# A change to a kernel

A Trainium2 kernel in raw Bass. Each change is traced through the code before it is run; then its result is given, and at the end why.

## The inputs

The reference program's inputs, by name, type and shape:

~~~text
L0_attn_a_x: float32 [4, 256, 512]
L0_attn_a_w_qkv: float32 [768, 512]
L0_attn_a_b_qkv: float32 [768]
L0_attn_a_w_o: float32 [512, 512]
L0_attn_a_b_o: float32 [512]
L0_attn_b_norm_w: float32 [512]
L0_attn_b_in_proj_w: float32 [18560, 512]
L0_attn_b_conv_w: float32 [10240, 4]
L0_attn_b_conv_b: float32 [10240]
L0_attn_b_dt_bias: float32 [128]
L0_attn_b_A_log: float32 [128]
L0_attn_b_Dp: float32 [128]
L0_attn_b_gnorm_w: float32 [8192]
L0_attn_b_out_proj_w: float32 [512, 8192]
L0_ffn_W_gate: float32 [1376, 512]
L0_ffn_W_up: float32 [1376, 512]
L0_ffn_W_down: float32 [512, 1376]
L1_attn_b_Wq: float32 [512, 512]
L1_attn_b_Wk: float32 [512, 512]
L1_attn_b_Wv: float32 [512, 512]
L1_attn_b_Wo: float32 [512, 512]
L1_ffn_gate_q: int32 [1376, 512]
L1_ffn_gate_scale: float32 [1376]
L1_ffn_gate_A: float32 [512, 32]
L1_ffn_gate_B: float32 [32, 1376]
L1_ffn_up_q: int32 [1376, 512]
L1_ffn_up_scale: float32 [1376]
L1_ffn_up_A: float32 [512, 32]
L1_ffn_up_B: float32 [32, 1376]
L1_ffn_down_q: int32 [512, 1376]
L1_ffn_down_scale: float32 [512]
L1_ffn_down_A: float32 [1376, 32]
L1_ffn_down_B: float32 [32, 512]
~~~

## The kernel

This version passes the check below. Parts that the changes do not touch are left out, as marked.

~~~python
from contextlib import ExitStack
import numpy as np
import concourse.bass as bass
from concourse import mybir
F32 = mybir.dt.float32
F32R = mybir.dt.float32r
BF16 = mybir.dt.bfloat16
I32 = mybir.dt.int32
ALU = mybir.AluOpType
ACT = mybir.ActivationFunctionType
AX = mybir.AxisListType
P = 128
BATCH, SEQ, D = 4, 256, 512
TOK = BATCH * SEQ
NT = TOK // P
KD = D // P
BT = SEQ // P
HALF = 512
# ... lines 19 to 26 left out
MH, MP, MG, MN, TAPS = 128, 64, 8, 128, 4
D_INNER = MH * MP
GF = D_INNER // MG
GM = GF // P
GH = MH // MG
STEPS = 2 * GM
NCOL = (GM + 2) * (TAPS + 1) + 2 * GM
# ... lines 34 to 36 left out
class Core:
    def __init__(self, nc, ctx):
# ... lines 39 to 45 left out
        sem = lambda name: ctx.enter_context(nc.semaphore(name))
# ... lines 47 to 83 left out
def norm_phase(nc, core, name, add=False, rms_col=None, whole=None):
# ... lines 85 to 87 left out
    with ExitStack() as ctx:
# ... lines 89 to 100 left out
        def evac(eng, half, f):
            out = high[:, f, half * HALF:(half + 1) * HALF]
            src = ps[:, half, f, :]
            if eng is nc.scalar:
                return eng.activation(out, src, ACT.Copy, scale=1.0 if wcol is None else wcol[:, f:f + 1])
# ... lines 106 to 108 left out
        def low_part(half, f):
            tok = slice(half * HALF, (half + 1) * HALF)
            src, hi, out = ps[:, half, f, :], core.xh[:, f, tok], core.xl[:, f, tok]
            if wcol is None:
                nc.vector.tensor_tensor(out, src, hi, ALU.subtract)
            else:
                nc.vector.scalar_tensor_tensor(out=out, in0=src, scalar=wcol[:, f:f + 1], in1=hi, op0=ALU.mult,
                                               op1=ALU.subtract)
# ... lines 117 to 121 left out
        def _(dve):
# ... lines 123 to 126 left out
            with dve.Fori(0, NT) as t:
                dve.bn_stats(st[:, t, :], core.x[:, t, :]).then_inc(s["stats"], 1)
            dve.wait_ge(s["stats"], NT * (run + 1))
            dve.tensor_tensor(DIFF, st[:, :, 1], st[:, :, 4], ALU.subtract)
# ... lines 131 to 144 left out
            for t in range(NT):
                ins = dve.tensor_scalar(xn[:, t, :], core.x[:, t, :], MEAN[:, t:t + 1], RSTD[:, t:t + 1],
                                        ALU.subtract, ALU.mult)
# ... lines 148 to 190 left out
    core.ln_links = links[0]
    core.ln_std += n_std
def slice_steps(eng, half, body):
    for f in range(2):
        body(f, FT * half + f, (half * FT + f) % 2)
    with eng.Fori(0, (FT - 2) // 2) as i:
# ... lines 197 to 204 left out
def ffn_phase(nc, core, name, w_gu, w_down):
    LAST = 2 * FT
    with ExitStack() as ctx:
# ... lines 208 to 221 left out
        (gu_high, gu_low, d_high, d_low, gate_ready, up_ready, silu_done, h_ready, h_high, h_low, down_done,
         acc_added) = (sem(n) for n in ("gu_high", "gu_low", "d_high", "d_low", "gate_ready", "up_ready", "silu_done",
# ... lines 224 to 237 left out
        def _(pe):
            for half in range(2):
                tok = slice(half * HALF, (half + 1) * HALF)
                def gate_up(step, slot):
                    pe.wait_ge(gu_low, step + 1)
                    for w, ready, used in ((0, gate_ready, silu_done), (1, up_ready, h_ready)):
# ... lines 244 to 249 left out
                def down(step, slot, first, last):
                    pe.wait_ge(d_low, step + 1)
                    if first and half:
                        pe.wait_ge(acc_added, 4)
                    pe.wait_ge(h_high, step + 1)
                    for t in range(4):
                        hi = hT_h[:, slot, t * P:(t + 1) * P]
                        pe.matmul(acc[:, t, :], hi, wd_h[:, slot, :], start=first, stop=False, skip_group_check=True)
# ... lines 258 to 270 left out
        def _(act):
            def silu_and_round(step, slot):
                act.wait_ge(gate_ready, step + 1)
# ... lines 274 to 277 left out
                act.activation(hT_h[:, slot, :], hT[:, slot, :], ACT.Copy).then_inc(h_high, 1)
            def work(f, step, slot):
# ... lines 280 to 282 left out
                act.activation(wgu_h[:, slot], wgu[:, slot], ACT.Copy).then_inc(gu_high, 1)
# ... lines 284 to 288 left out
                act.activation(wd_h[:, slot], wd[:, slot], ACT.Copy).then_inc(d_high, 1)
# ... lines 290 to 293 left out
        def _(pool):
            def rests(f, step, slot):
                pool.wait_ge(gu_high, step + 1)
                pool.tensor_tensor(wgu_l[:, slot], wgu[:, slot], wgu_h[:, slot], ALU.subtract).then_inc(gu_low, 1)
                pool.wait_ge(d_high, step + 1)
                pool.tensor_tensor(wd_l[:, slot], wd[:, slot], wd_h[:, slot], ALU.subtract).then_inc(d_low, 1)
# ... lines 300 to 302 left out
        def _(dve):
            def product(step, slot):
# ... lines 305 to 310 left out
                dve.tensor_tensor(hT_l[:, slot, :], hT[:, slot, :], hT_h[:, slot, :],
                                  ALU.subtract).then_inc(h_low, 1)
# ... lines 313 to 318 left out
def quant_ffn_phase(nc, core, name, w_gu, w_down, small):
    LAST = 2 * FT
    with ExitStack() as ctx:
# ... lines 322 to 340 left out
        gate = sb("gate", [P, HALF])
# ... lines 342 to 353 left out
        (small_loaded, scaled, lowx_ready, lowx_kept, gu_ready, d_ready, b_copied, gate_ready, up_ready,
         low_ready, low_kept, gate_kept, up_kept, silu_done, h_ready, h_high, h_low, down_done, lowh_kept, acc_scaled, rank_ready,
         x_added, acc_added) = (
            sem(n) for n in ("small_loaded", "scaled", "lowx_ready", "lowx_kept", "gu_ready",
                             "d_ready", "b_copied", "gate_ready", "up_ready", "low_ready", "low_kept", "gate_kept", "up_kept", "silu_done",
# ... lines 359 to 377 left out
        def _(pe):
# ... lines 379 to 390 left out
            for half in range(2):
# ... lines 392 to 403 left out
                def down(step, slot, first, last):
                    pe.wait_ge(d_ready, step + 1)
                    pe.wait_ge(h_ready, step + 1)
                    if first and half:
                        pe.wait_ge(acc_added, 4)
                    pe.matmul(ps_lowh[0:RANK, :], da_slot[:, slot, :], hT[:, slot, :], start=first, stop=last,
                              skip_group_check=True)
                    pe.wait_ge(h_high, step + 1)
                    for t in range(4):
                        pe.matmul(acc[:, t, :], hT_h[:, slot, t * P:(t + 1) * P], cd[:, slot, :], start=first,
# ... lines 414 to 419 left out
                def both(f, step, slot):
                    pe.wait_ge(gu_ready, step + 1)
                    pe.wait_ge(b_copied, step + 1)
                    codes_and_low(0, step, slot, gate_ready, gate_kept)
# ... lines 424 to 434 left out
        def _(act):
            for n in range(4):
                half, w = n // 2, n % 2
                act.wait_ge(lowx_ready, n + 1)
                act.activation(lowx[:, w, half * HALF:(half + 1) * HALF], (ps_low, ps_lowh)[w][0:RANK, :], ACT.Copy,
                               scale=LR_SCALE).then_inc(lowx_kept, 1)
            def copy_b(f, slot):
                act.activation(b_slot[:, slot, :, :], low_b[:, :, bass.ts(f, P)], ACT.Copy).then_inc(b_copied, 1)
            def keep_low(w, step):
# ... lines 444 to 446 left out
                act.activation(low[:, w, :], ps_low[:], ACT.Copy).then_inc(low_kept, 1)
            def round_h(step, slot):
                act.wait_ge(h_ready, step + 1)
                act.activation(hT_h[:, slot, :], hT[:, slot, :], ACT.Copy).then_inc(h_high, 1)
            def work(f, step, slot):
# ... lines 452 to 460 left out
                act.activation(sil[:], gate[:], ACT.Silu).then_inc(silu_done, 1)
# ... lines 462 to 467 left out
            def keep_lowh(half):
                act.wait_ge(down_done, FT * (half + 1))
                act.activation(lowh[:], ps_lowh[0:RANK, :], ACT.Copy, scale=LR_SCALE).then_inc(lowh_kept, 1)
# ... lines 471 to 476 left out
        def _(pool):
            pool.tensor_tensor(whole_x[:, :, HALF:], core.xh[:, :, HALF:], core.xl[:, :, HALF:],
                               ALU.add).then_inc(whole_ready[1], 1)
            def hidden(step, slot):
# ... lines 481 to 486 left out
                pool.tensor_tensor(hT_l[:, slot, :], hT[:, slot, :], hT_h[:, slot, :],
                                   ALU.subtract).then_inc(h_low, 1)
# ... lines 489 to 491 left out
        def _(dve):
# ... lines 493 to 503 left out
            def keep_gate(f, step):
                dve.wait_ge(gate_ready, step + 1)
                if not early(step, 1):
                    dve.wait_ge(silu_done, step)
                scale_and_add(0, f, step, gate).then_inc(gate_kept, 1)
# ... lines 509 to 545 left out
def across_batch_phase(nc, core, xT):
    B2 = BATCH * BATCH
    with ExitStack() as ctx:
# ... lines 549 to 563 left out
        def _(dve):
# ... lines 565 to 581 left out
            dve.tensor_tensor(ex[:], rows, mx[:].unsqueeze(2).broadcast_to((P, KD * BATCH, BATCH)),
                              ALU.subtract).then_inc(max_done, 1)
# ... lines 584 to 611 left out
def attention_phase(nc, core, name, w_qkv, w_o, kv_heads, causal, b_qkv=None, b_o=None):
# ... lines 613 to 626 left out
    with ExitStack() as ctx:
# ... lines 628 to 656 left out
        (w_loaded, xb_ready, piece_ready, piece_kept, v_ready, rotated, roped_ready, turned, qT_ready, k_dve, k_act,
         scores_ready, max_ready, probs_ready, pT_ready, pT_kept, pv_done, rec_ready, o_ready, oT_ready, oT_kept,
         out_ready, x_added, biased, tri_made) = (
            sem(n) for n in ("w_loaded", "xb_ready", "piece_ready", "piece_kept", "v_ready", "rotated",
# ... lines 661 to 668 left out
        def batches(eng, body):
            with eng.Fori(0, BATCH - 1) as b:
                body(b, False)
            body(BATCH - 1, True)
        def first(bn):
# ... lines 674 to 680 left out
        def _(sp):
            sp.dma_start(wq[:], w_qkv).then_inc(w_loaded, 16)
            sp.dma_start(wo[:], w_o).then_inc(w_loaded, 16)
            if bq is not None:
                sp.dma_start(bq[:], b_qkv.partition_broadcast(P)).then_inc(w_loaded, 16)
                sp.dma_start(bo[:], b_o.partition_broadcast(P)).then_inc(w_loaded, 16)
        @block.tensor
        def _(pe):
            def project(bn, i):
                t, at, width = pieces[i]
                if i == 0:
                    pe.wait_ge(xb_ready, bn + 1)
                    if not first(bn):
# ... lines 694 to 701 left out
            def turn(bn):
                pe.wait_ge(roped_ready, 2 * bn + 2)
                if not first(bn):
# ... lines 705 to 725 left out
            pe.wait_ge(w_loaded, 16 * n_small)
# ... lines 727 to 791 left out
        def _(dve):
            def keep_piece(bn, i):
                t, at, width = pieces[i]
                dve.wait_ge(piece_ready, N_PIECES * bn + i + 1)
                if i == 0 and not first(bn):
# ... lines 797 to 824 left out
            dve.wait_ge(w_loaded, 16 * n_small)
# ... lines 826 to 861 left out
        def _(pool):
            pool.sem_inc(x_added, X0)
            pool.wait_ge(w_loaded, 16 * n_small)
            def prepare(bn):
                if not first(bn):
# ... lines 867 to 869 left out
                if first(bn) and bo is not None:
# ... lines 871 to 873 left out
                for t in range(BT):
                    pool.wait_ge(piece_kept, N_PIECES * bn + N_PIECES // BT * (t + 1))
                    if t or not first(bn):
# ... lines 877 to 891 left out
            with pool.Fori(1, BATCH) as bn:
                prepare(bn)
        @block.scalar
        def _(act):
            def keep_piece(bn, i):
                t, at, width = pieces[i]
                act.wait_ge(piece_ready, N_PIECES * bn + i + 1)
                act.activation(raw[:, t, at:at + width], ps_x[:, 0:width], ACT.Copy).then_inc(piece_kept, 1)
            def keep_queries(bn):
                act.wait_ge(turned, 2 * bn + 1)
                act.activation(qT[:], ps_qT, ACT.Copy, scale=1.0 / float(HD) ** 0.5).then_inc(qT_ready, 1)
            def mask_keys_and_keep_values(bn):
                act.wait_ge(turned, 2 * bn + 2)
                act.activation(v[:], raw[:, :, D + KW:], ACT.Copy).then_inc(v_ready, 1)
                if kv_t > BANKS_K:
                    for g in range(HPT):
                        ins = act.activation(kT[:, BANKS_K:, g, :], ps_kT[:, BANKS_K:kv_t, :], ACT.Copy,
                                             scale=core.consts[:, C_HM + g:C_HM + g + 1])
                    ins.then_inc(k_act, 1)
            def keep_sums(b, t):
                act.wait_ge(oT_ready, 2 * b + t + 1)
                act.activation(oT[:], ps_x[:, :].rearrange("p (c q) -> p c q", q=P), ACT.Copy).then_inc(oT_kept, 1)
# ... lines 914 to 940 left out
def dt_phase(nc, core, mem, dram):
    with ExitStack() as ctx:
# ... lines 943 to 945 left out
        w_h, w_l = (sb(n, [P, KD, MH], F32R) for n in ("w_h", "w_l"))
# ... lines 947 to 953 left out
        expd, w_high, w_low = (sem(n) for n in ("expd", "w_high", "w_low"))
        block = ctx.enter_context(nc.Block())
        @block.sync
        def _(sp):
            sp.dma_start(w[:], dram["m_wdt"]).then_inc(loaded, 16)
            sp.dma_start(col[:, 0:1], dram["m_dtb"]).then_inc(loaded, 16)
            sp.dma_start(col[:, 1:2], dram["m_alog"]).then_inc(loaded, 16)
            sp.dma_start(mem.cols[:], dram["m_cols"]).then_inc(loaded, 16)
            sp.wait_ge(loaded, 64)
        @block.tensor
        def _(pe):
            pe.wait_ge(w_low, 1)
            for half in range(2):
                tok = slice(half * HALF, (half + 1) * HALF)
                for k in range(KD):
                    ins = split_product(pe, ps[:, half, :], w_h[:, k, :], w_l[:, k, :], core.xh[:, k, tok],
# ... lines 970 to 976 left out
        def _(act):
            act.wait_ge(loaded, 64)
            act.activation(w_h[:], w[:], ACT.Copy).then_inc(w_high, 1)
# ... lines 980 to 987 left out
        def _(dve):
# ... lines 989 to 993 left out
            dve.wait_ge(w_high, 1)
            dve.tensor_tensor(w_l[:], w[:], w_h[:], ALU.subtract).then_inc(w_low, 1)
# ... lines 996 to 1007 left out
            dve.tensor_tensor(mem.dec_l[:], dec[:], mem.dec_h[:], ALU.subtract)
            link(dve.memset(mem.start[:], 0.0))
            for b in range(2):
                dve.tensor_copy(mem.start[:, b * SEQ:b * SEQ + P], core.ident)
            dve.memset(mem.ones[:], 1.0)
            dve.wait_ge(turned, 1)
            dve.tensor_copy(mem.dt[:], ps_t[:])
def mix_phase(nc, core, mem, dram):
    with ExitStack() as ctx:
        sb = lambda n, shape, dt=F32: ctx.enter_context(nc.sbuf_tensor("mx_" + n, shape, dt))
        pb = lambda n, shape: ctx.enter_context(nc.psum_tensor("mx_" + n, shape, F32))
        sem = phase_semaphores(nc, ctx, "mx_")
        w = sb("w", [P, 2, 2, KD, P])
        w_h, w_l = (sb(n, [P, 2, 2, KD, P], F32R) for n in ("w_h", "w_l"))
        wout_h, wout_l = (sb(n, [P, GM, D], F32R) for n in ("wout_h", "wout_l"))
        yw_h, yw_l = (sb(n, [P, 2, 2, P], F32R) for n in ("yw_h", "yw_l"))
        cols = sb("cols", [P, NCOL])
        sel = sb("sel", [P, 2, 2, P], F32R)
        cacc = sb("cacc", [P, 2, HALF])
        G = sb("G", [P, BATCH, SEQ + P])
        hidT = sb("hidT", [P, 2, HALF])
        gateT = sb("gateT", [P, 2, HALF])
        hid = sb("hid", [P, 2, 4, P])
        L = sb("L", [P, 2, 2 * SEQ + 2 * P])
        M = sb("M", [P, 2, 2, 2 * SEQ + 2 * P])
        yg = sb("yg", [P, 2, HALF])
        yw = sb("yw", [P, GM, TOK])
        sqsum = sb("sqsum", [P, TOK])
        rms = sb("rms", [P, 3, NT])
        ps_hid = [pb(f"ps_hid{i}", [P, HALF]) for i in range(2)]
        ps_gate, ps_turn, ps_y, ps_misc = (pb(n, [P, HALF]) for n in ("ps_gate", "ps_turn", "ps_y", "ps_misc"))
        ps_dec = [pb(f"ps_dec{i}", [P, HALF]) for i in range(2)]
        flat_M = M[:, :, :, :].rearrange("p a b n -> p (a b n)")
        bT, cT = flat_M[:, 0:TOK], flat_M[:, TOK:2 * TOK]
        w_loaded = [sem(f"w_loaded{i}") for i in range(2)]
        AHEAD = {"conv_done": 2, "scanned": 2, "m_ready": 2, "gate_kept": 1, "gate_ready": 3, "values_kept": 1,
                 "y2_done": 2, "yg_done": 2, "yw_done": 2, "sq_added": 2, "out_added": 2, "out_ready": 1,
                 "g_ready": 4, "hidT_ready": 2, "sq_ready": 2, "w_low": 1}
        plain = ("w_high sel_ready part_high part_low part_used cols_ready hid_ready tap_done conv_chain g_kept turned dec_ready "
                 "y_ready sum_ready var_ready std_ready chain").split()
        s = {n: sem(n) for n in [*plain, *AHEAD]}
        block = ctx.enter_context(nc.Block())
        CONVS = STEPS + 4
        PAIRS = GM // 2
        SPLITS = 1 + GM + PAIRS
        LOADS = (SPLITS // 2, SPLITS - SPLITS // 2)
        UNITS = NT * PAIRS
        T1 = TAPS + 1
        def done(name, count):
            return AHEAD.get(name, 0) + count
        def col(i):
            return cols[:, i:i + 1]
        def column(i):
            return cols[:, bass.ds(i, 1)]
        def group_steps(eng, body):
            for q in range(4):
                body(q // 2, q, q)
            with eng.Fori(1, STEPS // 4 - 1) as i:
                for q in range(4):
                    body(2 * i + q // 2, 4 * i + q, q)
            for q in range(4):
                body(GM - 2 + q // 2, STEPS - 4 + q, q)
        def is_first(step):
            return isinstance(step, int) and step == 0
        def is_last(step):
# ... lines 1073 to 1089 stand in the diff
                def project(ps, slot, which, half):
                    tok = slice(half * HALF, (half + 1) * HALF)
                    for k in range(KD):
                        ins = split_product(pe, ps[:], w_h[:, slot, which, k, :], w_l[:, slot, which, k, :],
                                            core.xh[:, k, tok], core.xl[:, k, tok], k == 0, k == KD - 1)
                    return ins
                pe.wait_ge(s["w_low"], done("w_low", SPLITS * g + 1))
                for n in range(4):
                    pe.wait_ge(s["conv_done"], done("conv_done", CONVS * g + n - 1))
                    project(ps_hid[n % 2], 1, n // 2, n % 2).then_inc(s["hid_ready"], 1)
                def values_and_gate(tile, step, q):
                    half, slot = q % 2, q // 2
                    if half == 0:
                        pe.wait_ge(s["w_low"], done("w_low", SPLITS * g + tile + 2))
                    pe.wait_ge(s["conv_done"], done("conv_done", CONVS * g + 4 + step - 1))
                    project(ps_hid[half], slot, 0, half).then_inc(s["hid_ready"], 1)
                    pe.wait_ge(s["gate_kept"], done("gate_kept", STEPS * g + step))
                    project(ps_gate, slot, 1, half).then_inc(s["gate_ready"], 1)
                def decays(tile, step, q):
                    half = q % 2
                    if half == 0:
                        pe.wait_ge(s["sel_ready"], GM * g + tile + 1)
                    tok = slice(half * HALF, (half + 1) * HALF)
                    for hh in range(2):
                        pe.wait_ge(s["scanned"], done("scanned", 2 * (STEPS * g + step - 1) + hh + 1))
                        pe.matmul(ps_dec[hh][:], sel[:, q // 2, hh, :], mem.dec_h[:, tok], start=True, stop=False)
                        ins = pe.matmul(ps_dec[hh][:], sel[:, q // 2, hh, :], mem.dec_l[:, tok], start=False,
                                        stop=True)
                        ins.then_inc(s["dec_ready"], 1)
                def turn_values(step, q):
                    half = q % 2
                    pe.wait_ge(s["hidT_ready"], done("hidT_ready", CONVS * g + 4 + step + 1))
                    pe.wait_ge(s["values_kept"], done("values_kept", STEPS * g + step))
                    for t in range(4):
                        ins = pe.transpose(ps_turn[:, t * P:(t + 1) * P], hidT[:, half, t * P:(t + 1) * P],
                                           core.ident)
                    ins.then_inc(s["turned"], 1)
                def sums(step, q):
                    half = q % 2
                    pe.wait_ge(s["m_ready"], done("m_ready", 2 * (STEPS * g + step) + 2))
                    pe.wait_ge(s["values_kept"], done("values_kept", STEPS * g + step + 1))
                    pe.wait_ge(s["y2_done"], done("y2_done", STEPS * g + step))
                    for hh in range(2):
                        rows = slice(hh * MP, (hh + 1) * MP)
                        for b in range(2):
                            pe.matmul(ps_y[rows, b * SEQ:(b + 1) * SEQ], hid[:, half, 2 * b, rows],
                                      M[:, half, hh, b * SEQ:(b + 1) * SEQ], start=True, stop=False)
                            ins = pe.matmul(ps_y[rows, b * SEQ + P:(b + 1) * SEQ], hid[:, half, 2 * b + 1, rows],
                                            M[:, half, hh, 2 * SEQ + b * P:2 * SEQ + (b + 1) * P],
                                            start=False, stop=True)
                    ins.then_inc(s["y_ready"], 1)
                values_and_gate(0, 0, 0)
                pe.wait_ge(s["cols_ready"], g + 1)
                decays(0, 0, 0)
                pe.wait_ge(s["hidT_ready"], done("hidT_ready", CONVS * g + 4))
                pe.wait_ge(s["out_added"], done("out_added", NT * g))
                for b in range(BATCH):
                    if b >= 2:
                        pe.wait_ge(s["g_kept"], BATCH * g + b - 1)
                    ps = (ps_misc, ps_turn)[b % 2]
                    pe.matmul(ps[:, 0:SEQ], bT[:, b * SEQ:b * SEQ + P], cT[:, b * SEQ:(b + 1) * SEQ],
                              start=True, stop=True)
                    pe.matmul(ps[:, SEQ:SEQ + P], bT[:, b * SEQ + P:(b + 1) * SEQ],
                              cT[:, b * SEQ + P:(b + 1) * SEQ], start=True, stop=True).then_inc(s["g_ready"], 1)
                pe.wait_ge(s["g_kept"], BATCH * (g + 1))
                def step_of(tile, step, q):
                    if not is_first(step):
                        sums(step - 1, (q + 3) % 4)
                    turn_values(step, q)
                    if not is_last(step):
                        nxt = (tile if q % 2 == 0 else tile + 1, step + 1, (q + 1) % 4)
                        values_and_gate(*nxt)
                        decays(*nxt)
                group_steps(pe, step_of)
                sums(STEPS - 1, 3)
                pe.wait_ge(s["sq_added"], done("sq_added", STEPS * (g + 1)))
                pe.wait_ge(s["y2_done"], done("y2_done", STEPS * (g + 1)))
                for t in range(NT):
                    ins = pe.matmul(ps_y[:, t:t + 1], sqsum[:, t * P:(t + 1) * P], mem.ones[:], start=True, stop=True)
                ins.then_inc(s["sum_ready"], 1)
                for u in range(UNITS):
                    t, j = u // PAIRS, u % PAIRS
                    if j == 0:
                        pe.wait_ge(s["out_added"], done("out_added", NT * g + t - 1))
                    pe.wait_ge(s["part_low"], UNITS * g + u + 1)
                    if t == 0:
                        pe.wait_ge(s["w_low"], done("w_low", SPLITS * g + 1 + GM + j + 1))
                    ps = (ps_misc, ps_turn)[t % 2]
                    for m in range(2):
                        ins = split_product(pe, ps[:], yw_h[:, u % 2, m, :], yw_l[:, u % 2, m, :],
                                            wout_h[:, 2 * j + m, :], wout_l[:, 2 * j + m, :],
                                            j == 0 and m == 0, j == PAIRS - 1 and m == 1)
# ... lines 1182 to 1194 stand in the diff
                    act.wait_ge(s["hidT_ready"], done("hidT_ready", CONVS * g + unit - 1))
                    act.activation(cacc[:, half, :], ps_hid[half][:], ACT.Identity, scale=col(T1 * tile + TAPS - 1),
                                   bias=col(T1 * tile + TAPS)).then_inc(s["tap_done"], 1)
                def silu_of_conv(out, unit, half):
                    act.wait_ge(s["conv_done"], done("conv_done", CONVS * g + unit + 1))
                    act.activation(out, cacc[:, half, :], ACT.Silu).then_inc(s["hidT_ready"], 1)
                for n in range(4):
                    first_tap(GM + n // 2, n, n % 2)
                    if n:
                        m = n - 1
                        silu_of_conv((bT, cT)[m // 2][:, (m % 2) * HALF:(m % 2 + 1) * HALF], m, m % 2)
                silu_of_conv(cT[:, HALF:], 3, 1)
                def round_pair(j):
                    act.wait_ge(w_loaded[j % 2], 16 * (LOADS[j % 2] * g + (GM // 2 + j % 2) + j // 2 + 1))
                    act.wait_ge(s["out_ready"], done("out_ready", NT * g))
                    act.activation(wout_h[:, 2 * j:2 * j + 2, :], w[:, j % 2].rearrange("p a k n -> p a (k n)"),
                                   ACT.Copy).then_inc(s["w_high"], 1)
                def unit_used(u):
                    t, j = u // PAIRS, u % PAIRS
                    if j == PAIRS - 1:
                        act.wait_ge(s["out_ready"], done("out_ready", NT * g + t + 1))
                    else:
                        act.wait_ge(s["part_used"], (UNITS - NT) * g + (PAIRS - 1) * t + j + 1)
                def round_unit(u):
                    t, j = u // PAIRS, u % PAIRS
                    if u < 2:
                        act.wait_ge(s["yw_done"], done("yw_done", STEPS * (g + 1)))
                    else:
                        unit_used(u - 2)
                    act.activation(yw_h[:, u % 2], yw[:, 2 * j:2 * j + 2, t * P:(t + 1) * P],
                                   ACT.Copy).then_inc(s["part_high"], 1)
                def weigh_and_square(tile, step, q):
                    half = q % 2
                    act.wait_ge(s["yg_done"], done("yg_done", STEPS * g + step + 1))
                    act.activation(yw[:, tile, half * HALF:(half + 1) * HALF], yg[:, half, :], ACT.Copy,
                                   scale=col(T1 * (GM + 2) + GM + tile)).then_inc(s["yw_done"], 1)
                    act.wait_ge(s["yw_done"], done("yw_done", STEPS * g + step + 1))
                    act.activation(yg[:, half, :], yg[:, half, :], ACT.Square).then_inc(s["sq_ready"], 1)
                def step_of(tile, step, q):
                    half = q % 2
                    first_tap(tile, 4 + step, half)
                    if is_first(step):
                        for b in range(BATCH):
                            act.wait_ge(s["g_ready"], done("g_ready", BATCH * g + b + 1))
                            act.activation(G[:, b, :], (ps_misc, ps_turn)[b % 2][:, 0:SEQ + P],
                                           ACT.Copy).then_inc(s["g_kept"], 1)
                    act.wait_ge(s["gate_ready"], done("gate_ready", STEPS * g + step + 1))
                    act.wait_ge(s["yg_done"], done("yg_done", STEPS * g + step - 1))
                    act.activation(gateT[:, half, :], ps_gate[:], ACT.Silu).then_inc(s["gate_kept"], 1)
# ... lines 1244 to 1250 stand in the diff
                    step_of(step // 2, step, step % 4)
# ... lines 1252 to 1273 stand in the diff
                    pool.wait_ge(s["w_high"], SPLITS * g + 1 + GM + j + 1)
                    pool.tensor_tensor(wout_l[:, 2 * j:2 * j + 2, :], w[:, j % 2].rearrange("p a k n -> p a (k n)"),
                                       wout_h[:, 2 * j:2 * j + 2, :], ALU.subtract).then_inc(s["w_low"], 1)
                def add_squares(step, q):
                    half = q % 2
                    total = sqsum[:, half * HALF:(half + 1) * HALF]
                    pool.wait_ge(s["sq_ready"], done("sq_ready", STEPS * g + step + 1))
                    pool.wait_ge(s["sq_added"], done("sq_added", STEPS * g + step - 1))
                    pool.tensor_tensor(total, total, yg[:, half, :], ALU.add).then_inc(s["sq_added"], 1)
                def step_of(tile, step, q):
                    half = q % 2
                    for hh in range(2):
                        pool.wait_ge(s["scanned"], done("scanned", 2 * (STEPS * g + step) + hh + 1))
                        for lo, n, g0 in ((0, SEQ, 0), (2 * SEQ, P, SEQ)):
                            ins = pool.tensor_tensor(
                                M[:, half, hh, lo:lo + 2 * n].rearrange("p (b i) -> p b i", b=2),
                                L[:, hh, lo:lo + 2 * n].rearrange("p (b i) -> p b i", b=2),
# ... lines 1291 to 1297 stand in the diff
                        rest_of_pair(step - (STEPS - PAIRS + 1))
# ... lines 1299 to 1304 stand in the diff
                def pick_heads(tile, slot):
                    dve.tensor_copy(sel[:, slot], core.consts[:, bass.ds(C_ID + GH * g + 2 * tile, 2)].unsqueeze(
                        2).broadcast_to((P, 2, P))).then_inc(s["sel_ready"], 1)
                pick_heads(0, 0)
                dve.tensor_copy(cols[:], mem.cols[:, g, :])
                dve.memset(sqsum[:], 0.0).then_inc(s["cols_ready"], 1)
                dve.wait_ge(s["cols_ready"], g + 1)
                def conv(tile, unit, half):
                    pick = col if isinstance(tile, int) else column
                    acc = cacc[:, half, :].rearrange("p (b s) -> p b s", b=2)
                    src = ps_hid[half][:, :].rearrange("p (b s) -> p b s", b=2)
                    dve.wait_ge(s["tap_done"], CONVS * g + unit + 1)
                    for back in range(1, TAPS):
                        if back > 1:
                            dve.wait_ge(s["conv_chain"], 2 * (CONVS * g + unit) + back - 1)
                        ins = dve.scalar_tensor_tensor(
                            out=acc[:, :, back:], in0=src[:, :, 0:SEQ - back], scalar=pick(T1 * tile + TAPS - 1 - back),
                            in1=acc[:, :, back:], op0=ALU.mult, op1=ALU.add)
                        ins.then_inc(s["conv_chain" if back < TAPS - 1 else "conv_done"], 1)
                for n in range(4):
                    conv(GM + n // 2, n, n % 2)
                def scans(step, q):
                    for hh in range(2):
                        dve.wait_ge(s["dec_ready"], 2 * (STEPS * g + step) + hh + 1)
                        dve.wait_ge(s["m_ready"], done("m_ready", 2 * (STEPS * g + step - 1) + hh + 1))
                        dve.tensor_tensor_scan(L[:, hh, 0:2 * SEQ], ps_dec[hh][:], mem.start[:], 0.0,
                                               ALU.mult, ALU.add)
                        for b in range(2):
                            ins = dve.tensor_tensor_scan(L[:, hh, 2 * SEQ + b * P:2 * SEQ + (b + 1) * P],
                                                         ps_dec[hh][:, b * SEQ + P:(b + 1) * SEQ], core.ident, 0.0,
                                                         ALU.mult, ALU.add)
                        ins.then_inc(s["scanned"], 1)
                def gated(tile, step, q):
                    half = q % 2
                    pick = col if isinstance(tile, int) else column
                    dve.wait_ge(s["y_ready"], STEPS * g + step + 1)
                    dve.wait_ge(s["sq_added"], done("sq_added", STEPS * g + step - 1))
                    dve.scalar_tensor_tensor(out=yg[:, half, :], in0=hidT[:, half, :], scalar=pick(T1 * (GM + 2) + tile),
                                             in1=ps_y[:], op0=ALU.mult, op1=ALU.add).then_inc(s["y2_done"], 1)
                    dve.wait_ge(s["y2_done"], done("y2_done", STEPS * g + step + 1))
                    dve.wait_ge(s["gate_kept"], done("gate_kept", STEPS * g + step + 1))
                    dve.tensor_tensor(yg[:, half, :], yg[:, half, :], gateT[:, half, :], ALU.mult).then_inc(s["yg_done"], 1)
                def keep_values(tile, step, q):
                    half = q % 2
                    dve.wait_ge(s["turned"], STEPS * g + step + 1)
                    dts = mem.dt[:, 4 * half:4 * half + 4, bass.ds(GH * g + 2 * tile, 2)]
                    dve.tensor_tensor(hid[:, half].rearrange("p t (h d) -> p t h d", h=2),
                                      ps_turn[:, :].rearrange("p (t h d) -> p t h d", t=4, h=2),
                                      dts.unsqueeze(3).broadcast_to((P, 4, 2, MP)), ALU.mult).then_inc(
                                          s["values_kept"], 1)
                def rest_of_unit(u):
                    t, j = u // PAIRS, u % PAIRS
                    dve.wait_ge(s["part_high"], UNITS * g + u + 1)
                    dve.tensor_tensor(yw_l[:, u % 2], yw[:, 2 * j:2 * j + 2, t * P:(t + 1) * P], yw_h[:, u % 2],
                                      ALU.subtract).then_inc(s["part_low"], 1)
                def add_to_residual(t):
                    dve.wait_ge(s["out_ready"], done("out_ready", NT * g + t + 1))
                    xt = core.x[:, t, :]
                    dve.scalar_tensor_tensor(out=xt, in0=(ps_misc, ps_turn)[t % 2][:], scalar=rms[:, 2, t:t + 1],
                                             in1=xt, op0=ALU.mult, op1=ALU.add).then_inc(s["out_added"], 1)
                def step_of(tile, step, q):
                    if q % 2 == 0 and not (isinstance(step, int) and step == STEPS - 2):
                        pick_heads(tile + 1, 1 - q // 2)
# ... lines 1368 to 1373 left out
                gated(GM - 1, STEPS - 1, 3)
                dve.wait_ge(s["sum_ready"], g + 1)
                dve.tensor_scalar(rms[:, 0, :], ps_y[:, 0:NT], 1.0 / (GM * P), EPS, ALU.mult,
# ... lines 1377 to 1382 left out
                for u in range(4, UNITS):
                    rest_of_unit(u)
                    if u % PAIRS == 1:
                        add_to_residual(u // PAIRS - 1)
# ... lines 1387 to 1395 left out
def mamba_phase(nc, core, dram):
    with ExitStack() as ctx:
        mem = MixerArrays(nc, ctx)
        dt_phase(nc, core, mem, dram)
        mix_phase(nc, core, mem, dram)
def program(nc, dram, out, parts=None):
    with ExitStack() as ctx:
        core = Core(nc, ctx)
        load_phase(nc, core, dram["x"], dram["consts"])
        for part in parts or ("attn0", "ffn0", "mamba", "ffn0", "across", "ffn1", "attn1", "ffn1"):
            if part == "attn0":
                norm_phase(nc, core, "na0")
                attention_phase(nc, core, "a0", dram["a0_w"], dram["a0_wo"], KV_HEADS, True,
                                dram["a0_b"], dram["a0_bo"])
            elif part == "attn1":
                norm_phase(nc, core, "na1")
                attention_phase(nc, core, "a1", dram["a1_w"], dram["a1_wo"], HEADS, False)
            elif part == "ffn0":
                norm_phase(nc, core, f"nf{core.ln_runs}")
                ffn_phase(nc, core, f"f{core.ln_runs}", dram["f0_gu"], dram["f0_down"])
            elif part == "ffn1":
                norm_phase(nc, core, f"nf{core.ln_runs}")
                quant = {k: dram["f1_" + k] for k in ("a", "da", "b", "db", "s_gu", "s_d")}
                quant_ffn_phase(nc, core, f"f{core.ln_runs}", dram["f1_gu"], dram["f1_down"], quant)
            elif part == "across":
                with nc.sbuf_tensor("xT", [P, KD, TOK], F32) as xT:
                    norm_phase(nc, core, "nab", whole=xT)
                    across_batch_phase(nc, core, xT)
            elif part == "mamba":
                norm_phase(nc, core, "nm", add=True, rms_col=dram["m_norm"])
                mamba_phase(nc, core, dram)
        store_phase(nc, core, out)
def rope_tables():
    inv = (1.0 / np.float32(10000.0) ** (np.arange(0, HD, 2, dtype=np.float32) / np.float32(HD))).astype(np.float32)
    ang = np.arange(SEQ, dtype=np.float32)[:, None] * inv[None, :]
    cos, sin = np.cos(ang).astype(np.float32), np.sin(ang).astype(np.float32)
    return np.concatenate([cos, cos], 1), np.concatenate([-sin, sin], 1)
def constants():
    c = np.zeros((P, NCONST), np.float32)
    c[:, C_ID:C_ID + P] = np.eye(P, dtype=np.float32)
    c[:, C_HM:C_HM + HPT] = np.arange(P)[:, None] // HD == np.arange(HPT)[None, :]
    cos, sin = rope_tables()
    c[:, C_COS:C_COS + BT * HD] = cos.reshape(BT, P, HD).transpose(1, 0, 2).reshape(P, BT * HD)
    c[:, C_SIN:C_SIN + BT * HD] = sin.reshape(BT, P, HD).transpose(1, 0, 2).reshape(P, BT * HD)
    c[:, C_TRI:C_TRI + P] = np.where(np.arange(P)[None, :] > np.arange(P)[:, None], MASKED, 0.0)
    return c
def k_major(w):
    return np.ascontiguousarray(w.T.reshape(w.shape[1] // P, P, w.shape[0]).transpose(1, 0, 2))
def pad_to(a, n, axis):
    shape = list(a.shape)
    shape[axis] = n - shape[axis]
    return np.concatenate([a, np.zeros(shape, a.dtype)], axis)
def ffn_tiles(gate, up, down):
    g, u = (pad_to(w, F_PAD, 0).reshape(FT, P, KD, P).transpose(0, 3, 2, 1) for w in (gate, up))
    return (np.ascontiguousarray(np.stack([g, u], 2)),
            np.ascontiguousarray(pad_to(down, F_PAD, 1).T.reshape(FT, P, D)))
def layout(i):
    a = {k: np.asarray(v) for k, v in i.items()}
    d = {"x": a["L0_attn_a_x"].reshape(TOK, D), "consts": constants()}
    w, b = a["L0_attn_a_w_qkv"], a["L0_attn_a_b_qkv"]
    halves = np.concatenate([np.arange(0, HD, 2), np.arange(1, HD, 2)])
    group = HEADS // KV_HEADS
    q_rows = (np.arange(D).reshape(KV_HEADS, group, HD).transpose(1, 0, 2)[:, :, halves]).reshape(-1)
    k_rows = D + np.arange(KV_HEADS * HD).reshape(KV_HEADS, HD)[:, halves].reshape(-1)
    v_rows = D + KV_HEADS * HD + np.arange(KV_HEADS * HD)
    rows = np.concatenate([q_rows, k_rows, v_rows])
    d["a0_w"] = k_major(w[rows])
    d["a0_b"] = b[rows]
    o_cols = np.arange(D).reshape(KV_HEADS, group, HD).transpose(1, 0, 2).reshape(-1)
    d["a0_wo"] = k_major(a["L0_attn_a_w_o"][:, o_cols])
    d["a0_bo"] = a["L0_attn_a_b_o"]
    d["a1_w"] = k_major(np.concatenate([a["L1_attn_b_" + n] for n in ("Wq", "Wk", "Wv")], 0))
    d["a1_wo"] = k_major(a["L1_attn_b_Wo"])
    d["f0_gu"], d["f0_down"] = ffn_tiles(a["L0_ffn_W_gate"], a["L0_ffn_W_up"], a["L0_ffn_W_down"])
    q = {k[7:]: v for k, v in a.items() if k.startswith("L1_ffn_")}
    d["f1_gu"], d["f1_down"] = ffn_tiles(q["gate_q"], q["up_q"], q["down_q"])
    d["f1_a"] = np.ascontiguousarray(
        np.stack([q[n].reshape(KD, P, RANK).transpose(1, 0, 2) for n in ("gate_A", "up_A")], 1))
    d["f1_da"] = np.ascontiguousarray(pad_to(q["down_A"], F_PAD, 0).reshape(FT, P, RANK).transpose(1, 0, 2))
    d["f1_b"] = np.ascontiguousarray(np.stack([pad_to(q[n], F_PAD, 1) for n in ("gate_B", "up_B")], 1))
    d["f1_db"] = q["down_B"]
    d["f1_s_gu"] = np.stack([pad_to(q[n], F_PAD, 0).reshape(FT, P).T for n in ("gate_scale", "up_scale")], 1)
    d["f1_s_d"] = q["down_scale"]
# ... lines 1479 to 1487 stand in the diff
    t_hid = taps[:D_INNER].reshape(MG, GM, P, TAPS + 1)
    t_bc = taps[D_INNER:].reshape(2, MG, P, TAPS + 1).transpose(1, 0, 2, 3)
    cols = np.concatenate([t_hid, t_bc], 1).transpose(2, 0, 1, 3).reshape(P, MG, -1)
    per_feature = lambda v: v.reshape(MG, GM, P).transpose(2, 0, 1)
    dp = per_feature(np.repeat(a["L0_attn_b_Dp"], MP))
    d["m_cols"] = np.ascontiguousarray(np.concatenate([cols, dp, per_feature(a["L0_attn_b_gnorm_w"])], 2))
    d["m_dtb"] = a["L0_attn_b_dt_bias"][:, None]
    d["m_alog"] = a["L0_attn_b_A_log"][:, None]
    d["m_norm"] = np.ascontiguousarray(a["L0_attn_b_norm_w"].reshape(KD, P).T)
    return {k: np.ascontiguousarray(v) for k, v in d.items()}
def kernel(**inputs):
    import concourse.bacc as _bacc
    from concourse.bass_utils import run_bass_kernel_spmd as _run
    nc = _bacc.Bacc("TRN2", target_bir_lowering=False, num_devices=1)
    arrays = layout(inputs)
    dram = {k: nc.dram_tensor(f"in_{k}", v.shape, mybir.dt.from_np(v.dtype), kind="ExternalInput").ap()
            for k, v in arrays.items()}
    out = nc.dram_tensor("out_x", (TOK, D), F32, kind="ExternalOutput").ap()
    program(nc, dram, out)
    r = _run(nc, [{f"in_{k}": v for k, v in arrays.items()}], core_ids=[0])
    return r.results[0]["out_x"].reshape(BATCH, SEQ, D)
~~~

## The check

Each version is built for the chip and then run in the instruction-level simulator with its race detector on. The run must end, and the outputs must be finite and agree with the reference within bounds. A version can fail by a data race, a semaphore race, a deadlock, NaN or inf, wrong values, a read of memory that it has not written, or a refusal by the build. The simulator fills memory that was never written with NaN and refuses most reads of bytes that still belong to an earlier tile.

## Change 1, to the kernel above

~~~diff
--- before.py
+++ after.py
@@ -1073,17 +1073,21 @@
             return isinstance(step, int) and step == STEPS - 1
         @block.sync
         def _(sp):
+            sp.dma_start(w[:, 1], dram["m_first"][0, 0]).then_inc(w_loaded[1], 16)
+            sp.dma_start(w[:, 0], dram["m_first"][0, 1]).then_inc(w_loaded[0], 16)
             with sp.Fori(0, MG) as g:
-                sp.wait_ge(s["w_low"], done("w_low", SPLITS * g))
-                sp.dma_start(w[:, 1], dram["m_wbc"][g]).then_inc(w_loaded[1], 16)
-                with sp.Fori(0, GM // 2) as i:
-                    for j in range(2):
-                        sp.wait_ge(s["w_low"], done("w_low", SPLITS * g + 2 * i + j))
-                        sp.dma_start(w[:, j], dram["m_w"][g, 2 * i + j]).then_inc(w_loaded[j], 16)
+                def load_tile(tile):
+                    sp.wait_ge(s["w_low"], done("w_low", SPLITS * g + tile))
+                    sp.dma_start(w[:, tile % 2], dram["m_w"][g, tile - 1]).then_inc(w_loaded[tile % 2], 16)
+                for tile in range(1, GM):
+                    load_tile(tile)
                 for j in range(PAIRS):
                     sp.wait_ge(s["w_low"], done("w_low", SPLITS * g + GM + j))
                     sp.dma_start(w[:, j % 2].rearrange("p a k n -> p a (k n)"),
                                  dram["m_wout"][g, :, 2 * j:2 * j + 2]).then_inc(w_loaded[j % 2], 16)
+                for i in range(2):
+                    sp.wait_ge(s["w_low"], done("w_low", SPLITS * (g + 1)))
+                    sp.dma_start(w[:, 1 - i], dram["m_first"][g + 1, i]).then_inc(w_loaded[1 - i], 16)
         @block.tensor
         def _(pe):
             with pe.Fori(0, MG) as g:
@@ -1182,13 +1186,13 @@
                     ins.then_inc(s["out_ready"] if j == PAIRS - 1 else s["part_used"], 1)
         @block.scalar
         def _(act):
+            def round_weights(slot, loads, gates):
+                act.wait_ge(w_loaded[slot], 16 * loads)
+                act.wait_ge(s["gate_ready"], done("gate_ready", gates))
+                act.activation(w_h[:, slot], w[:, slot], ACT.Copy).then_inc(s["w_high"], 1)
+            round_weights(1, 1, 0)
+            round_weights(0, 1, 0)
             with act.Fori(0, MG) as g:
-                def round_weights(slot, loads, gates):
-                    act.wait_ge(w_loaded[slot], 16 * loads)
-                    act.wait_ge(s["gate_ready"], done("gate_ready", STEPS * g + gates))
-                    act.activation(w_h[:, slot], w[:, slot], ACT.Copy).then_inc(s["w_high"], 1)
-                round_weights(1, LOADS[1] * g + 1, 0)
-                round_weights(0, LOADS[0] * g + 1, -2)
                 act.wait_ge(s["cols_ready"], g + 1)
                 def first_tap(tile, unit, half):
                     act.wait_ge(s["hid_ready"], CONVS * g + unit + 1)
@@ -1244,7 +1248,8 @@
                     silu_of_conv(hidT[:, half, :], 4 + step, half)
                     nxt = tile + 1
                     if half == 0 and nxt < GM:
-                        round_weights(nxt % 2, LOADS[nxt % 2] * g + nxt // 2 + 1 + nxt % 2, 2 * (nxt - 1))
+                        round_weights(nxt % 2, LOADS[nxt % 2] * g + nxt // 2 + 1 + nxt % 2,
+                                      STEPS * g + 2 * (nxt - 1))
                     if not is_first(step):
                         weigh_and_square(tile if q % 2 else tile - 1, step - 1, (q + 3) % 4)
                 for step in range(STEPS):
@@ -1252,22 +1257,25 @@
                     if step >= STEPS - PAIRS:
                         round_pair(step - (STEPS - PAIRS))
                 weigh_and_square(GM - 1, STEPS - 1, 3)
-                for u in range(4):
+                for u in range(2):
                     round_unit(u)
                 act.wait_ge(s["var_ready"], g + 1)
                 act.activation(rms[:, 1, :], rms[:, 0, :], ACT.Sqrt).then_inc(s["std_ready"], 1)
-                for u in range(4, UNITS):
+                for u in range(2, UNITS):
                     round_unit(u)
+                    if u in (UNITS // 2, UNITS // 2 + PAIRS):
+                        i = int(u > UNITS // 2)
+                        round_weights(1 - i, LOADS[1 - i] * (g + 1) + 1, STEPS * (g + 1))
         @block.gpsimd
         def _(pool):
             for name, count in AHEAD.items():
                 pool.sem_inc(s[name], count)
+            def rest_of_weights(slot, g, index):
+                pool.wait_ge(s["w_high"], SPLITS * g + index + 1)
+                pool.tensor_tensor(w_l[:, slot], w[:, slot], w_h[:, slot], ALU.subtract).then_inc(s["w_low"], 1)
+            rest_of_weights(1, 0, 0)
+            rest_of_weights(0, 0, 1)
             with pool.Fori(0, MG) as g:
-                def rest_of_weights(slot, index):
-                    pool.wait_ge(s["w_high"], SPLITS * g + index + 1)
-                    pool.tensor_tensor(w_l[:, slot], w[:, slot], w_h[:, slot], ALU.subtract).then_inc(s["w_low"], 1)
-                rest_of_weights(1, 0)
-                rest_of_weights(0, 1)
                 pool.wait_ge(s["g_kept"], BATCH * (g + 1))
                 pool.wait_ge(s["cols_ready"], g + 1)
                 def rest_of_pair(j):
@@ -1291,7 +1299,7 @@
                                 G[:, 2 * half:2 * half + 2, g0:g0 + n], ALU.mult)
                         ins.then_inc(s["m_ready"], 1)
                     if half == 0 and not (isinstance(step, int) and step == STEPS - 2):
-                        rest_of_weights(1 - q // 2, tile + 2)
+                        rest_of_weights(1 - q // 2, g, tile + 2)
                     if not is_first(step):
                         add_squares(step - 1, (q + 3) % 4)
                     if isinstance(step, int) and step > STEPS - PAIRS:
@@ -1299,6 +1307,8 @@
                 group_steps(pool, step_of)
                 add_squares(STEPS - 1, 3)
                 rest_of_pair(PAIRS - 1)
+                rest_of_weights(1, g + 1, 0)
+                rest_of_weights(0, g + 1, 1)
         @block.vector
         def _(dve):
             with dve.Fori(0, MG) as g:
@@ -1479,9 +1489,11 @@
     w = a["L0_attn_b_in_proj_w"]
     gate = w[:D_INNER].reshape(MG, GM, P, KD, P)
     hid = w[D_INNER:2 * D_INNER].reshape(MG, GM, P, KD, P)
-    d["m_w"] = np.ascontiguousarray(np.stack([hid, gate], 2).transpose(0, 1, 5, 2, 4, 3))
+    tiles = np.stack([hid, gate], 2).transpose(0, 1, 5, 2, 4, 3)
+    d["m_w"] = np.ascontiguousarray(tiles[:, 1:])
     bc = w[2 * D_INNER:2 * D_INNER + 2 * MG * MN].reshape(2, MG, P, KD, P)
-    d["m_wbc"] = np.ascontiguousarray(bc.transpose(1, 4, 0, 3, 2))
+    first = np.stack([bc.transpose(1, 4, 0, 3, 2), tiles[:, 0]], 1)
+    d["m_first"] = np.concatenate([first, first[:1]], 0)
     d["m_wdt"] = k_major(w[2 * D_INNER + 2 * MG * MN:])
     d["m_wout"] = np.ascontiguousarray(a["L0_attn_b_out_proj_w"].T.reshape(MG, GM, P, D).transpose(0, 2, 1, 3))
     taps = np.concatenate([a["L0_attn_b_conv_w"], a["L0_attn_b_conv_b"][:, None]], 1)
~~~

### Trace

1. Hunks in order.
   - SP: two loads move before the loop (`m_first[0, 0]` to `w[:, 1]`, `m_first[0, 1]` to `w[:, 0]`). Tiles 1..7 come from a Python loop, then the pairs, then two loads of `m_first[g + 1, i]`. Semaphores `w_low` and `w_loaded[0/1]`.
   - ACT: `round_weights` moves out of the loop and takes absolute counts, with two calls in front. It touches `w`, `w_h`, `w_high`, `gate_ready`.
   - ACT step: the third argument gains `STEPS * g`.
   - ACT tail: units 0..1 instead of 0..3 before `var_ready`; two roundings inside the later unit loop.
   - Pool: `rest_of_weights` moves out and takes `g`; two calls in front and two at the loop's end. It touches `w_l`, `w_low`.
   - Host: `m_w` loses tile 0; `m_first` replaces `m_wbc`.

2. Constants: GM = 8, STEPS = 16, PAIRS = 4, SPLITS = 13, LOADS = (6, 7), NT = 8, UNITS = 32. `w_low` starts 1 ahead and `gate_ready` 3 ahead. Split indices in a group: 0 is B/C (slot 1), t + 1 is tile t (slot t % 2), 9 + j is pair j (slot j % 2).

3. Host shapes. `tiles` is (8, 8, P, 2, KD, P), so `tiles[:, 1:]` has 7 tiles and `tile - 1` runs 0..6. `bc.transpose(1, 4, 0, 3, 2)` is (8, P, 2, KD, P), as is `tiles[:, 0]`. The stack is (8, 2, P, 2, KD, P) and the concatenation makes 9 rows. At g = 7, `m_first[g + 1, i]` reads row 8, the appended copy, so it is in bounds. Entry 0 is B/C and goes to slot 1; entry 1 is tile 0 and goes to slot 0. With `w[:, 1 - i]`, i = 0 gives slot 1 and i = 1 gives slot 0. Contents and slots match what PE projects (`project(ps_hid[n % 2], 1, ...)` for B/C, slot 0 for tile 0).

4. Can a load overwrite `w` before both readers are done? Tile 1 waits `w_low` >= 1 + 13g + 1, so index 0 (B/C, slot 1) is split. Tile 2 waits for two splits, covering tile 0 in slot 0. Tile 7 waits for seven, covering index 6, tile 5 in slot 1. Pair 0 waits for eight (tile 6 is index 7), and pair 3 for eleven (pair 1 is index 10). The next group's loads wait for 13(g + 1), so pairs 2 and 3 are split. Pool splits only after `w_high`, so ACT's read is also finished. The prologue loads go into memory new to this phase and need no predecessor inside it.

5. Do the `w_loaded` counts still name the right load? Slot 1 in group 0: B/C 1, tiles 1, 3, 5, 7 are 2..5, pairs 1 and 3 are 6 and 7, next B/C is 8. The code asks 1, then `nxt // 2 + 1 + nxt % 2` = 2 for tile 1 and 5 for tile 7, `4 + 1 + 0 + 1` = 6 for pair 1, and `7 * (0 + 1) + 1` = 8. Slot 0: tile 0 is 1, tiles 2, 4, 6 are 2..4, pairs 5 and 6, next tile 0 is 7 = `6 * 1 + 1`. In group 7 the last asks are 57 and 49, which the extra loads supply. The Trainium skill's DMA page warns that two transfers in flight on one semaphore can satisfy a wait early. Here each slot has its own semaphore, and a slot's next load waits for a split that came after ACT's wait for the previous load. At most one is in flight per semaphore.

6. Does the order of `w_high` and `w_low` increments hold? ACT: B/C, tile 0 in front; tiles 1..7, with tile 7 rounded inside step 12 and pair 0 after that step; pairs 1..3 after steps 13..15; then B/C of g + 1 at u = 16 and tile 0 at u = 20. `i = int(u > UNITS // 2)` is 0 then 1, giving slots 1 then 0. Pool waits 13g + index + 1 in the same order, ending `rest_of_pair(3)`, then `rest_of_weights(1, g + 1, 0)` for 13(g + 1) + 1 and the next for + 2. Pool's following iteration begins at index 2. The sequence is unbroken.

7. Is `w_h` or `w_l` overwritten while PE still reads it? For the early roundings ACT waits `gate_ready` at 3 + 16(g + 1), so every gate projection of group g is complete; these are the last reads of both slots. The slot 0 wait was 16g - 2 in the new group's terms before, so it is now stricter. Pool writes `w_l` after ACT's `w_high`, so it inherits that wait. For tile nxt >= 2 the wait 16g + 2(nxt - 1) covers tile nxt - 2. For nxt = 1 the count is 16g, which does not itself cover B/C; but that rounding comes after `first_tap` waited for `hid_ready` of unit 4, issued by PE after B/C, and the Trainium skill's TensorE page says matmuls complete in program order. Closed. The prologue waits for 3, met by Pool's `sem_inc`, which precedes Pool's own splits.

8. Does the earlier `w_low` let PE run ahead harmfully? PE reaches the next group only after unit 31, which needs `part_low` 31, hence ACT's round of unit 31. Its unit operands are `yw_*` and `wout_*`, which the new writes do not touch. In the next group PE still waits `conv_done` for `ps_hid` and `out_added` before writing `ps_misc`/`ps_turn`.

9. Can the tail lock up? ACT at u = 16 waits for the B/C load; SP waits for split 13(g + 1); Pool needs `sq_ready` of step 15 and pair 3's rounding, both issued by ACT before any unit. None waits for a later unit. Pool then parks on ACT's u = 16 and u = 20, while PE's unit loop needs only pair splits already made. No cycle.

10. Does moving `var_ready` after two units create one? DVE waits `sum_ready`, which PE raises before any unit, and then runs the `tensor_scalar` that feeds the variance. Lines 1377 to 1382, holding the increment and the first `rest_of_unit` calls, are left out. The earlier act order required units 0 and 1 to be split before the square root, because `round_unit(2)` waits for unit 0's use and `round_unit(3)` for unit 1's. If DVE splits 0..3 before it waits for the square root, ACT now raises `std_ready` first and then rounds 2 and 3, which need only PE's use of 0 and 1. The new order only issues `std_ready` earlier. `rms[:, 0]` is still read behind `var_ready`.

11. Removed neighbours: the loop heads lost ACT's waits on `w_loaded` and `gate_ready`, and Pool's on `w_high`. ACT's next operation still waits `cols_ready`, `hid_ready` and `hidT_ready`; Pool's waits `g_kept` and `cols_ready`. The writes of `cacc`, `bT` and `M` are guarded by those and by PE's order. Last trip: the surplus loads are consumed by ACT and Pool, so no transfer is left outstanding.

12. No fault is found. The riskiest new access is ACT's rounding of the next B/C into `w_h[:, 1]` at u = 16, closed by `act.wait_ge(s["gate_ready"], done("gate_ready", gates))` with 16(g + 1). The remaining doubt is the hidden DVE tail. The forecast is a pass.

Verdict before the run: it passes the check (chance of passing: 89 in 100).

### Result

The version passed the check.

## Why change 1 passed

A near version failed with a data race:

~~~text
RaceCondition: Single-core race (core 0)
WRITE(mx_w) without proper synchronization with prior op READ(mx_w) which is Activation instruction #484, but this WRITE is only synchronized with Activation instructions through #483. The current op is SDMA packets on HWDGE queue of SP (qSPDynamicHW) engines 0,1,2,3,4,5,6,7,8,9,10,11,12,13,14,15 (#68 on engine 0).
Prior Instruction I-4823 : ACT Activation wait:S[mx_out_ready]>=R[Activation_tmp_4751] out=[dt.float32r@mx_wout_h_set+3072:[[4096, 128], [1, 1024]]] in=[dt.float32@mx_w_set+1024:[[2048, 128], [1, 1024]], 0, 1, 0] func=ActivationFunctionType.Copy  update:S[mx_w_high]++1
[cut]
~~~

From that version to this one:

~~~diff
--- before.py
+++ after.py
@@ -1087,5 +1087,5 @@
                                  dram["m_wout"][g, :, 2 * j:2 * j + 2]).then_inc(w_loaded[j % 2], 16)
                 for i in range(2):
-                    sp.wait_ge(s["w_low"], done("w_low", SPLITS * (g + 1) - 1 + i))
+                    sp.wait_ge(s["w_low"], done("w_low", SPLITS * (g + 1)))
                     sp.dma_start(w[:, 1 - i], dram["m_first"][g + 1, i]).then_inc(w_loaded[1 - i], 16)
         @block.tensor
~~~

The easiest place to break it was SP's early load of the next group's B/C weights into `w[:, 1]`. Pair 3's output weights occupy that slot last. ACT reads them in `round_pair(3)` and Pool reads them in `rest_of_pair(3)`, whose split is index 12, the thirteenth and last of the group.

`sp.wait_ge(s["w_low"], done("w_low", SPLITS * (g + 1)))` demands all 13 splits. Pool increments `w_low` after reading `w`, and before that it waits for ACT's `w_high`, so both readers have finished. The same count covers pair 2 in slot 0.

The near version waited for `SPLITS * (g + 1) - 1 + i`. For i = 0 that is 12 splits in group 0, ending at index 11, pair 2, which lives in the other slot. The message's prior read is of `mx_w_set+1024`, slot 1, with output `mx_wout_h_set+3072`. As 3072 = 6 × 512, that is `wout_h[:, 6:8]`, pair 3. The current op is an SDMA write of `mx_w` from SP's queue. It does not print the load's source, but it is likely the i = 0 load.

The rule comes from the code: a slot's reload must wait for the last split of that same slot. ACT's later rounding is kept off `w_h` by the `gate_ready` count of 16(g + 1).

On a chip. No chip run of this version is shown, and a pass in the simulator leaves that open.

The trace in hindsight. The forecast was right. Step 4 decided it: "The next group's loads wait for 13(g + 1), so pairs 2 and 3 are split."

False: step 8, "needs `part_low` 31"; unit 31 waits for 32 in group 0. Step 9, "needs only pair splits"; PE's unit loop also waits for `part_low` and `out_added`. Step 10, "only issues `std_ready` earlier"; the rounding of units 2 and 3 also moves behind ACT's `var_ready` wait. Had DVE split units 2 and 3 before raising `var_ready`, that would lock up.

Step 10 rested on DVE's left-out lines; the result settles in the simulator that no such lock-up occurs. Step 12 named a different riskiest access from the one the near version broke.

To carry over. When a prefetch into an alternating buffer moves to the end of a loop, name the last user of that exact slot and check that the awaited count includes that user's own increment, not the other slot's.
